# A change to a kernel

A Trainium2 kernel in raw Bass. Each change is traced through the code before it is run; then its result is given, and at the end why.

## The inputs

From the reference program:

~~~python
kernel_name = 'mk_gnn_resnorm_d2_gnn_r8_3d297f'
~~~

The reference program's inputs, by name, type and shape:

~~~text
x: float32 [6250, 256]
src: int32 [100000]
dst: int32 [100000]
L0_gnn_Wq: float32 [256, 256]
L0_gnn_Wk: float32 [256, 256]
L0_gnn_Wv: float32 [256, 256]
L0_gnn_ln_g: float32 [256]
L0_gnn_ln_b: float32 [256]
L0_gnn_W1: float32 [256, 1024]
L0_gnn_b1: float32 [1024]
L0_gnn_prelu_alpha: float32 [1024]
L0_gnn_W2: float32 [1024, 256]
L0_gnn_b2: float32 [256]
L1_gnn_W: float32 [256, 256]
L1_gnn_b: float32 [256]
~~~

## The kernel

This version passes the check below. Parts that the changes do not touch are left out, as marked.

~~~python
from contextlib import ExitStack
import concourse.bass as bass
from concourse import mybir
ALU = mybir.AluOpType
ACT = mybir.ActivationFunctionType
AX = mybir.AxisListType
F32 = mybir.dt.float32
BF16 = mybir.dt.bfloat16
I32 = mybir.dt.int32
P = 128
N_NODES, F, HEADS = 6250, 256, 8
DH = F // HEADS
# ... lines 13 to 18 left out
WINS = -(-N_NODES // P)
# ... lines 20 to 23 left out
TROWS = 112
TPR = -(-TILES // TROWS)
TILES_PAD = TROWS * TPR
GS = 4
RING = 4
LAP = GS * RING
assert LAP * HEADS == P
SLOTS = -(-(TILES + WINS - 1) // (2 * LAP)) * 2 * LAP
SLOTS_TAB = -(-SLOTS // P) * P
SC = SLOTS_TAB // P
LAPS = SLOTS // LAP
AW = F + HEADS + 1
RW = F + AW
ENDS = 2 * LAP + 1
assert SLOTS % (2 * LAP) == 0 and SLOTS_TAB >= SLOTS + LAP and TILES_PAD >= TILES
# ... lines 39 to 55 left out
def build(nc, x, xT, edges, wqkv, ln_g, ln_b, w1, b1, alpha, w2, b2, wT, bl, out):
    with ExitStack() as top:
# ... lines 58 to 68 left out
        e.iota_f = e.sb("iota_f", [P, P], F32, top)
        e.ident_f = e.sb("ident_f", [P, P], F32, top)
# ... lines 71 to 74 left out
        with ExitStack() as life:
            e.head_eq = e.sb("head_eq", [P, P], F32, life)
            e.slot_sel = e.sb("slot_sel", [P, LAP], F32, life)
            e.apart = e.sb("apart", [P, LAPS, 2, ENDS], BF16, life)
            e.goes_on = e.sb("goes_on", [P, LAPS], F32, life)
            e.first_loc = e.sb("first_loc", [P, LAPS], F32, life)
# ... lines 81 to 100 left out
def build_tables(nc, e):
    with ExitStack() as ctx:
# ... lines 103 to 109 left out
        own = e.sb("own", [WINS, SLOTS_TAB], F32, ctx)
# ... lines 111 to 123 left out
        own_key = e.sb("own_key", [P, 2, SLOTS_TAB // LAP], F32, ctx)
# ... lines 125 to 142 left out
        def _(pool):
            pool.wait_ge(tab_d, 14)
            pool.wait_ge(ed_out, 16)
            for c in range(SC):
                pool.indirect_dma_start(out=got[:, c, :], out_offset=None, in_=e.edge_rows[:, :],
                                        in_offset=bass.IndirectOffsetOnAxis(ap=tile_i[:, c:c + 1], axis=0)
                                        ).then_inc(rows_in, 16)
        @block.vector
        def _(dve):
# ... lines 152 to 163 left out
            step(dve.tensor_tensor(wcol[:, 2:3], wcol[:, 1:2], wcol[:, 0:1], ALU.subtract))
# ... lines 165 to 167 left out
            step(dve.tensor_tensor(wcol[:, 5:6], wcol[:, 0:1], wcol[:, 3:4], ALU.subtract))
            step(dve.tensor_scalar(begun[:], e.slot_row[:], wcol[:, 3:4], None, ALU.is_ge))
            step(dve.tensor_scalar(ended[:], e.slot_row[:], wcol[:, 4:5], None, ALU.is_ge))
            step(dve.tensor_tensor(own[:], begun[:], ended[:], ALU.subtract))
# ... lines 172 to 175 left out
            step(dve.tensor_scalar(win_base[:], ps_s[:, SC:2 * SC], float(P), None, ALU.mult))
            dve.wait_ge(rows_in, 16 * SC)
            step(dve.tensor_tensor(loc_f[:], got[:, :, P:2 * P],
                                   win_base[:].unsqueeze(2).to_broadcast([P, SC, P]), ALU.subtract))
            step(dve.tensor_scalar(in_lo[:], loc_f[:], 0.0, None, ALU.is_ge))
            step(dve.scalar_tensor_tensor(in_both[:], loc_f[:], float(P), in_lo[:], ALU.is_lt, ALU.mult))
            step(dve.tensor_scalar(node1[:], got[:, :, P:2 * P], 1.0, None, ALU.add))
            step(dve.tensor_tensor(key[:], node1[:], in_both[:], ALU.mult))
            step(dve.tensor_copy(src_f[:], got[:, :, 0:P]))
            step(dve.tensor_tensor(e.cut[:, :, 1:P], key[:, :, 1:P], key[:, :, 0:P - 1], ALU.not_equal))
            step(dve.tensor_scalar(e.cut[:, :, 1:P], e.cut[:, :, 1:P], -BIG, None, ALU.mult))
            step(dve.tensor_tensor(end_diag[:], e.ident_f[:].unsqueeze(1).unsqueeze(1).to_broadcast([P, 2, SC, P]),
                                   key[:, :, P - 1::1 - P].rearrange("p c e -> p e c").unsqueeze(3).to_broadcast(
                                       [P, 2, SC, P]), ALU.mult))
# ... lines 190 to 194 left out
            for c in range(SC):
                dve.wait_ge(tab_pe, 6 + c)
                step(dve.tensor_copy(e.src_idx[:, c * P:(c + 1) * P], ps_t[:, c % 4, 0, :]))
                step(dve.tensor_scalar(e.neg_loc[:, c * P:(c + 1) * P], ps_t[:, c % 4, 1, :], -1.0, None, ALU.mult))
            step(dve.tensor_copy(e.ident_b[:], e.ident_f[:]))
            step(dve.tensor_reduce(e.slot_sel[:], e.ident_f[:].rearrange("p (h s) -> p s h", s=LAP),
# ... lines 201 to 204 left out
            step(dve.tensor_tensor(picked[:].rearrange("p e (l s) -> p e l s", s=LAP),
                                   end_key[:].rearrange("p e (l s) -> p e l s", s=LAP),
                                   e.slot_sel[:].unsqueeze(1).unsqueeze(1).to_broadcast([P, 2, SLOTS_TAB // LAP, LAP]),
                                   ALU.mult))
            step(dve.tensor_reduce(own_key[:], picked[:].rearrange("p e (l s) -> p e l s", s=LAP), AX.X, ALU.add))
            step(dve.memset(e.apart[:, 0, :, ENDS - 1:ENDS], 1.0))
            for side in range(2):
                mine = own_key[:, 1 - side, 0:LAPS].unsqueeze(2)
                for end in range(2):
                    step(dve.tensor_tensor(e.apart[:, :, side, end * LAP:(end + 1) * LAP],
                                           end_key[:, end, 0:SLOTS].rearrange("p (l s) -> p l s", s=LAP),
                                           mine.to_broadcast([P, LAPS, LAP]), ALU.not_equal))
                step(dve.tensor_tensor(e.apart[:, 1:LAPS, side, ENDS - 1:ENDS],
                                       end_key[:, 0, LAP - 1:SLOTS - 1:LAP].unsqueeze(2), mine[:, 1:LAPS],
                                       ALU.not_equal))
            step(dve.tensor_scalar(e.goes_on[:].unsqueeze(2), e.apart[:, :, 0, ENDS - 1:ENDS], 0.0, None,
                                   ALU.is_equal))
            step(dve.tensor_scalar(e.apart[:], e.apart[:], -BIG, None, ALU.mult))
            step(dve.tensor_scalar(first_win[:], e.win_at[:, 0:SLOTS:LAP], -float(P), -1.0, ALU.mult, ALU.add))
            step(dve.tensor_tensor(e.first_loc[:], end_key[:, 1, 0:SLOTS:LAP], first_win[:], ALU.add))
        @block.tensor
        def _(pe):
# ... lines 227 to 237 left out
            for c in range(SC):
                pe.matmul(ps_s[:, c:c + 1], own[:, c * P:(c + 1) * P], wcol[:, 5:6], start=True, stop=True)
# ... lines 240 to 252 left out
            for c in range(SC):
                if c >= 4:
                    pe.wait_ge(tab_d, 26 + 2 * (c - 3))
                pe.transpose(ps_t[:, c % 4, 0, :], src_f[:, c, :], e.ident_f[:])
                pe.transpose(ps_t[:, c % 4, 1, :], loc_f[:, c, :], e.ident_f[:]).then_inc(tab_pe, 1)
def sort_edges(nc, e):
    with ExitStack() as ctx:
        unsorted_at = e.sb("unsorted_at", [1, 1], I32, ctx)
        ones = e.sb("s_ones", [P, P], F32, ctx)
        earlier = e.sb("earlier", [P, P], F32, ctx)
# ... lines 263 to 314 left out
        def _(sp):
            reg = flag_of(sp)
            with sp.If_ne(reg, 0):
                for n in range(2):
                    with sp.Fori(0, T) as t:
                        sp.wait_ge(tile_free, t + (n * T + 1))
                        sp.dma_start(pair_i[:], e.edges[bass.ds(t, 1), :].rearrange("o (c p) -> p (o c)", p=P),
                                     allow_slow_non_contiguous=True).then_inc(tile_in, 16)
                        sp.dma_start(row_i[:], e.edges[bass.ds(t, 1), P:2 * P].to_broadcast([P, P])
# ... lines 324 to 329 left out
        def _(pool):
            reg = flag_of(pool)
            with pool.If_ne(reg, 0):
# ... lines 333 to 342 left out
                pool.affine_select(ident[:], ones[:], [[-1, P]], ALU.is_equal, 0.0, base=0,
                                   channel_multiplier=1).then_inc(s_consts, 1)
                with pool.Fori(0, T) as t:
                    pool.wait_ge(to_made, t + 1)
                    pool.sem_inc(send_turns, 1)
                    pool.indirect_dma_start(out=e.sorted_pairs[:, :],
                                            out_offset=bass.IndirectOffsetOnAxis(ap=to_i[:, 0:1], axis=0),
# ... lines 350 to 354 left out
        def _(dve):
# ... lines 356 to 366 left out
            def make_hots(n, t, step):
# ... lines 368 to 371 left out
                step(dve.tensor_tensor(hot_win[:], reached[:, 0:WINS_PAD], reached[:, 1:WINS_PAD + 1], ALU.subtract))
                step(dve.tensor_reduce(win_no[:], reached[:, 1:WINS_PAD + 1], AX.X, ALU.add))
                step(dve.scalar_tensor_tensor(loc[:], win_no[:], -float(P), dst_f[:], ALU.mult, ALU.add))
                step(dve.tensor_scalar(hot_loc[:], node_in[:], loc[:, 0:1], None, ALU.is_equal))
                dve.sem_inc(hots_made, 1)
            with dve.If_ne(reg, 0):
# ... lines 378 to 392 left out
                step(dve.tensor_tensor(wins_sum[:], wins_sum[:], ps_pick[:, 0:WINS_PAD], ALU.subtract))
                step(dve.tensor_tensor(place[:], wins_sum[:], ps_turn[:, 0:WINS_PAD], ALU.add))
                dve.sem_inc(places_made, 1)
                with dve.Fori(0, T) as t:
# ... lines 397 to 402 left out
                    step(dve.tensor_tensor(picked[:], hot_win[:], ps_pick[:, 0:WINS_PAD], ALU.mult))
                    step(dve.tensor_reduce(at[:, 0:1], picked[:], AX.X, ALU.add))
                    step(dve.tensor_scalar(same[:], row_f[:], dst_f[:, 0:1], None, ALU.is_equal))
                    step(dve.tensor_tensor(same_earlier[:], same[:], earlier[:], ALU.mult))
# ... lines 407 to 442 left out
def project(nc, e):
    assert WINS_PAD % (2 * QB) == 0 and Q_SCALE == 2.0 ** -4
    with ExitStack() as ctx:
# ... lines 446 to 465 left out
        def _(sp):
            def load(i, b):
                wait(sp, projected, (2 * i + b - 1) * QB)
                sp.dma_start(xt[:, b], xT_v[:, :, bass.ds((2 * i + b) * (QB * P), QB * P)]).then_inc(xt_in[b], 16)
            def store(i, b):
                sp.wait_ge(kv_copied, (2 * i + b + 1) * QB)
                sp.dma_start(kv_v[:, bass.ds((2 * i + b) * QB, QB), :], kv_sb[:, b]).then_inc(kv_stored[b], 16)
            def lap(i, last):
                for b in range(2):
                    store(i, b)
                    if not last:
# ... lines 477 to 487 left out
        def _(pool):
# ... lines 489 to 496 left out
            pool.iota(e.iota_f[:], [[1, P]], base=0, channel_multiplier=0,
                      allow_small_or_imprecise_dtypes=True).then_inc(consts, 1)
            pool.memset(e.ident_f[:], 0.0).then_inc(consts, 1)
# ... lines 500 to 504 left out
            pool.affine_select(e.ident_f[:], e.ident_f[:], [[-1, P]], ALU.not_equal, 1.0, base=0,
                               channel_multiplier=1).then_inc(consts, 1)
            pool.affine_select(e.head_eq[:].rearrange("p (h s) -> p h s", s=LAP),
                               e.head_eq[:].rearrange("p (h s) -> p h s", s=LAP),
                               [[-LAP, HEADS], [0, LAP]], ALU.is_ge, 0.0, base=0,
                               channel_multiplier=1).then_inc(consts, 1)
            pool.wait_ge(consts, 12)
            pool.affine_select(e.head_eq[:].rearrange("p (h s) -> p h s", s=LAP),
                               e.head_eq[:].rearrange("p (h s) -> p h s", s=LAP),
                               [[LAP, HEADS], [0, LAP]], ALU.is_ge, 0.0, base=LAP - 1,
# ... lines 515 to 517 left out
        def _(pe):
            def lap(i, last):
# ... lines 520 to 536 left out
        def _(act):
            def lap(i, last):
# ... lines 539 to 547 left out
        def _(dve):
            def lap(i, last):
                for t in range(2 * QB):
                    done = 2 * QB * i + t
                    dve.wait_ge(projected, done + 1)
                    dve.tensor_scalar(e.q_all[:, bass.ds(done * F, F)], ps_q[:, t % 2, 0:F], Q_SCALE, None,
                                      ALU.mult).then_inc(q_kept, 1)
            def mark_falls():
# ... lines 556 to 561 left out
                last = TROWS - 1
# ... lines 563 to 567 left out
                step(dve.tensor_tensor(falls[0:last, 0, 0:1], tile_next[0:last, 0:1], dst[0:last, TPR - 1, P - 1:P],
# ... lines 569 to 582 left out
def following(i, par, by):
    return (i + (par + by) // 2, (par + by) % 2)
# ... lines 585 to 587 left out
def edge_attention(nc, e):
    with ExitStack() as ctx:
# ... lines 590 to 593 left out
        score = e.sb("score", [P, 2, HEADS, LAP], F32, ctx)
        below = e.sb("below", [P, HEADS, LAP], F32, ctx)
# ... lines 596 to 602 left out
        drop = e.sb("drop", [P, 2], F32, ctx)
        node_hot = e.sb("node_hot", [P, P], F32, ctx)
        head_drop = e.sb("head_drop", [P, HEADS], F32, ctx)
        rescale = e.sb("rescale", [P, HEADS], F32, ctx)
        ps_hot = e.ps("ps_hot", [P, 2, GS, P], BF16, ctx)
        ps_lap = e.ps("ps_lap", [P, 512], F32, ctx)
# ... lines 609 to 632 left out
        drop_exp = e.sem("drop_exp")
        m_made = e.sem("m_made")
        m_turned = e.sem("m_turned")
        below_made = e.sem("below_made")
        exps_put = e.sem("exps_put")
        drop_rows_made = e.sem("drop_rows_made")
        node_dropped = e.sem("node_dropped")
        rescale_d = e.sem("rescale_d")
# ... lines 641 to 649 left out
        def weigh(eng, par, g):
            rows = kv[:, par, g, :, F:2 * F].rearrange("p j (h d) -> p j h d", d=DH)
            exps = kv[:, par, g, :, 2 * F:2 * F + HEADS].unsqueeze(3).to_broadcast([P, GS, HEADS, DH])
            return eng.tensor_tensor(rows, rows, exps, ALU.mult)
        @block.sync
        def _(sp):
            def turn(i, par, left):
                wait(sp, m_made, 2 * i + par - 1)
                for h in range(HEADS):
                    sp.dma_start(cut[h * LAP:(h + 1) * LAP, par, :],
                                 e.cut_rows[bass.ds((2 * i + par) * LAP, LAP), :]).then_inc(cut_in[par], 16)
            edge_laps(sp, turn)
        @block.gpsimd
        def _(pool):
            def weigh_last(i, par):
                pool.wait_ge(exps_put, 2 * i + par + 1)
                pool.sem_inc(pool_turns, 1)
                weigh(pool, par, RING - 1).then_inc(last_weighed, 1)
            def turn(i, par, left):
                if not isinstance(i, int) or i > 0:
                    weigh_last(i - 1, par)
                for g in range(RING):
                    n = group_no(i, par, g)
                    pool.wait_ge(staged, 2 * i + par + 1)
                    wait(pool, summed, GS * (n - 2 * RING + 1))
                    pool.sem_inc(pool_turns, 1)
                    for j in range(GS):
                        pool.indirect_dma_start(out=kv[:, par, g, j, 0:2 * F], out_offset=None, in_=e.kv_rows[:, :],
                                                in_offset=bass.IndirectOffsetOnAxis(ap=e.stage[:, par, g, j:j + 1],
                                                                                    axis=0)
                                                ).then_inc(rows_in[par][g], 16)
            edge_laps(pool, turn)
            weigh_last(LAPS // 2 - 1, 0)
            weigh_last(LAPS // 2 - 1, 1)
        @block.scalar
        def _(act):
            def stage_lap(i, par):
                for g in range(RING):
                    wait(act, rows_in[par][g], 16 * GS * i)
                act.sem_inc(act_turns, 1)
                act.activation(e.stage[:, par].rearrange("p g j -> p (g j)"),
                               e.src_idx[:, bass.ds((2 * i + par) * LAP, LAP)], ACT.Copy).then_inc(staged, 1)
            def make_hot(i, par, g, hot, far, made, free_sem, free_value):
                n = group_no(i, par, g)
                wait(act, free_sem, free_value)
                act.sem_inc(act_turns, 1)
                for j in range(GS):
                    ins = act.activation(hot[:, g % 2, j, :], e.iota_f[:], ACT.Abs,
                                         bias=e.neg_loc[:, bass.ds(n * GS + j, 1)])
                ins.then_inc(far, 1)
                act.wait_ge(far, n + 1)
                act.activation(hot[:, g % 2], hot[:, g % 2], ACT.Relu, bias=1.0, scale=-1.0).then_inc(made, 1)
            def hot_for_score(i, par, g):
                make_hot(i, par, g, hot_s, s_far, hot_s_made, hot_turned, group_no(i, par, g) - 1)
            def hot_for_sum(i, par, g):
                make_hot(i, par, g, hot_m, m_far, hot_m_made, summed, GS * (group_no(i, par, g) - 1))
            def copy_turned(i, par, g):
                n = group_no(i, par, g)
                act.wait_ge(hot_turned, n + 1)
                wait(act, q_picked, 2 * (n - 1))
                act.activation(hot_t[:, g % 2], ps_hot[:, g % 2], ACT.Copy).then_inc(hot_t_copied, 1)
            def exps(i, par):
                lap = 2 * i + par
                act.wait_ge(dropped, lap + 1)
                act.activation(drop[:, 1:2], drop[:, 0:1], ACT.Exp).then_inc(drop_exp, 1)
                act.wait_ge(below_made, lap + 1)
                act.activation(kv[:, par].rearrange("p g j w -> p (g j) w")[:, :, 2 * F:2 * F + HEADS],
                               below[:].rearrange("p h s -> p s h"), ACT.Exp).then_inc(exps_put, 1)
            def turn(i, par, left):
                if left > 1:
                    stage_lap(*following(i, par, 2))
                for g in range(RING):
                    after = RING * (left + 1) - 1 - g
                    if after >= 8:
                        hot_for_score(*ahead(i, par, g, 8))
                    if after >= 7:
                        copy_turned(*ahead(i, par, g, 7))
                    if after >= 1:
                        hot_for_sum(*ahead(i, par, g, 1))
                if left:
                    exps(*following(i, par, 1))
            stage_lap(0, 0)
            stage_lap(0, 1)
            hot_for_score(0, 0, 0)
            for n in range(7):
                hot_for_score(*ahead(0, 0, n, 1))
                copy_turned(*ahead(0, 0, n, 0))
            hot_for_sum(0, 0, 0)
            act.wait_ge(cleared, 2)
            exps(0, 0)
            edge_laps(act, turn)
        @block.vector
        def _(dve):
            regs = [dve.alloc_register(f"sum_win{j}") for j in range(GS)]
            lap_reg = dve.alloc_register("lap_win")
            LAP_STEPS = 6
            def multiply_half(i, par, g, half):
                if half == 0:
                    dve.wait_ge(rows_in[par][g], 16 * GS * (i + 1))
                dve.wait_ge(q_picked, 2 * group_no(i, par, g) + half + 1)
                rows = kv[:, par, g, 2 * half:2 * half + 2, 0:F]
                dve.tensor_tensor(rows, rows, ps_q[:, half], ALU.mult).then_inc(multiplied, 1)
            def score_group(i, par, g):
                n = group_no(i, par, g)
                if g == 0:
                    wait(dve, below_made, 2 * i + par - 1)
                dve.wait_ge(multiplied, 2 * n + 2)
                dve.tensor_reduce(score[:, par, :, g * GS:(g + 1) * GS].rearrange("p h j -> p j h"),
                                  kv[:, par, g, :, 0:F].rearrange("p j (h d) -> p j h d", d=DH),
                                  AX.X, ALU.add).then_inc(scored, 1)
            def weigh_group(i, par, g):
                if g == 0:
                    dve.wait_ge(exps_put, 2 * i + par + 1)
                weigh(dve, par, g).then_inc(weighed, 1)
            def add_slot(i, par, g, j):
                n = group_no(i, par, g)
                if j == 0:
                    dve.reg_load(regs, e.win_at[0:1, bass.ds(n * GS, GS)])
                win = dve.snap(regs[j], min_val=0, max_val=WINS_PAD - 1)
                dve.wait_ge(summed, GS * n + j + 1)
                wait(dve, added, GS * n + j)
                dst = e.acc[:, bass.ds(win * AW, AW)]
                dve.tensor_tensor(dst, dst, ps_sum[:, j, 0:AW], ALU.add).then_inc(added, 1)
            def own_ends(i, par):
                lap = 2 * i + par
                dve.wait_ge(cut_in[par], 16 * HEADS * (i + 1))
                dve.wait_ge(score_turned, lap + 1)
                dve.tensor_tensor_scan(run[:], cut[:, par, 0:P], turned_score, -BIG, ALU.add,
                                       ALU.max).then_inc(lap_d, 1)
                dve.tensor_tensor_scan(run_b[:, ::-1], cut[:, par, P:0:-1], turned_score[:, ::-1], -BIG, ALU.add,
                                       ALU.max).then_inc(lap_d, 1)
            def spread_own(i, par):
                dve.wait_ge(lap_d, LAP_STEPS * (2 * i + par) + 2)
                dve.tensor_scalar(spread[:, 0:LAP], e.slot_sel[:], run[:, P - 1:P], None,
                                  ALU.mult).then_inc(lap_d, 1)
                dve.tensor_scalar(spread[:, LAP:2 * LAP], e.slot_sel[:], run_b[:, 0:1], None,
                                  ALU.mult).then_inc(spread_made, 1)
            def candidates(i, par):
                lap = 2 * i + par
# ... lines 789 to 794 stand in the diff
            def maxima(i, par):
                lap = 2 * i + par
                dve.wait_ge(lap_d, LAP_STEPS * lap + 5)
                dve.tensor_tensor_scan(run[:], cut[:, par, 0:P], turned_score, end_max[:, 0:1], ALU.add,
                                       ALU.max).then_inc(lap_d, 1)
                dve.scalar_tensor_tensor(drop[:, 0:1], all_ends[:, ENDS - 1:ENDS], end_max[:, 0:1],
                                         e.goes_on[:, bass.ds(lap, 1)], ALU.subtract, ALU.mult).then_inc(dropped, 1)
                dve.wait_ge(lap_d, LAP_STEPS * lap + 6)
                dve.tensor_tensor_scan(top_m[:, ::-1], cut[:, par, P:0:-1], run[:, ::-1], end_max[:, 1:2], ALU.add,
                                       ALU.max).then_inc(m_made, 1)
            def keep_last(i, par):
# ... lines 806 to 823 stand in the diff
                dve.tensor_scalar(rescale[:], node_drop, 1.0, None, ALU.add).then_inc(rescale_d, 1)
            def bring_down(i, par):
                lap = 2 * i + par
                dve.reg_load(lap_reg, e.win_at[0:1, bass.ds(lap * LAP, 1)])
                win = dve.snap(lap_reg, min_val=0, max_val=WINS_PAD - 1)
                dve.wait_ge(rescale_d, RESCALE_STEPS * lap + 3)
                wait(dve, added, LAP * lap)
                sums = e.acc[:, bass.ds(win * AW, F)].rearrange("p (h d) -> p h d", d=DH)
                dve.tensor_tensor(sums, sums, rescale[:].unsqueeze(2).to_broadcast([P, HEADS, DH]),
                                  ALU.mult).then_inc(rescale_d, 1)
                exps = e.acc[:, bass.ds(win * AW + F, HEADS)]
                dve.tensor_tensor(exps, exps, rescale[:], ALU.mult).then_inc(rescale_d, 1)
            def turn(i, par, left):
                nxt = following(i, par, 1)
                last = RING - 1
                for g in range(RING):
                    far = g > 0 and RING * (left + 1) - 1 - g >= RING + 1
                    if g > 0:
                        if left:
                            score_group(*nxt, g)
# ... lines 844 to 852 stand in the diff
                    if far:
                        multiply_half(*ahead(i, par, g, RING + 1), 1)
                    if g == 0:
                        bring_down(i, par)
                    else:
                        if left and g == last:
                            spread_own(*nxt)
# ... lines 860 to 865 stand in the diff
                        add_slot(i, par, g - 1, 3)
                if left:
                    candidates(*nxt)
                add_slot(i, par, last, 0)
                if left:
                    ends_max(*nxt)
                add_slot(i, par, last, 1)
# ... lines 873 to 888 stand in the diff
            for g in range(RING):
                multiply_half(0, 0, g, 0)
                multiply_half(0, 0, g, 1)
                score_group(0, 0, g)
            own_ends(0, 0)
            multiply_half(0, 1, 0, 0)
            spread_own(0, 0)
            multiply_half(0, 1, 0, 1)
            candidates(0, 0)
            ends_max(0, 0)
# ... lines 899 to 906 stand in the diff
        def _(pe):
            regs = [pe.alloc_register(f"pick_win{j}") for j in range(GS)]
            def turn_hot(i, par, g):
                n = group_no(i, par, g)
                pe.wait_ge(hot_s_made, n + 1)
                wait(pe, hot_t_copied, n)
                for j in range(GS):
                    mm = pe.transpose(ps_hot[:, g % 2, j, :], hot_s[:, g % 2, j, :], e.ident_b[:])
                mm.then_inc(hot_turned, 1)
            def pick_half(i, par, g, half):
                n = group_no(i, par, g)
                if half == 0:
                    pe.reg_load(regs, e.win_at[0:1, bass.ds(n * GS, GS)])
                    pe.wait_ge(hot_t_copied, n + 1)
                wait(pe, multiplied, 2 * n + half - 1)
                for j in range(2 * half, 2 * half + 2):
                    win = pe.snap(regs[j], min_val=0, max_val=WINS_PAD - 1)
                    mm = pe.matmul(ps_q[:, half, j % 2, :], hot_t[:, g % 2, j, :],
                                   e.q_all[:, bass.ds(win * F, F)], start=True, stop=True)
                mm.then_inc(q_picked, 1)
            def sum_group(i, par, g):
                n = group_no(i, par, g)
                pe.wait_ge(hot_m_made, n + 1)
                if g < RING - 1:
                    pe.wait_ge(weighed, (2 * i + par) * (RING - 1) + g + 1)
                else:
                    pe.wait_ge(last_weighed, 2 * i + par + 1)
                for j in range(GS):
                    wait(pe, added, GS * (n - 1) + j + 1)
                    pe.matmul(ps_sum[:, j, 0:AW], hot_m[:, g % 2, j, :], kv[:, par, g, j, F:RW],
                              start=True, stop=True).then_inc(summed, 1)
            def turn_score(i, par):
                lap = 2 * i + par
                pe.wait_ge(scored, RING * (lap + 1))
                wait(pe, below_made, lap)
                pe.transpose(turned_score, score[:, par].rearrange("p h s -> p (h s)"), e.ident_f[:]).then_inc(score_turned, 1)
            def spread_ends(i, par):
                pe.wait_ge(spread_made, 2 * i + par + 1)
                pe.matmul(all_ends, e.head_eq[:], spread[:], start=True, stop=True).then_inc(ends_spread, 1)
            def turn_m(i, par):
                lap = 2 * i + par
                pe.wait_ge(m_made, lap + 1)
                pe.transpose(turned_m, top_m[:], e.ident_f[:]).then_inc(m_turned, 1)
            def drop_nodes(i, par):
                pe.wait_ge(drop_rows_made, 2 * i + par + 1)
                pe.matmul(node_drop, node_hot[:], head_drop[:], start=True, stop=True).then_inc(node_dropped, 1)
            def turn(i, par, left):
                nxt = following(i, par, 1)
                for g in range(RING):
                    after = RING * (left + 1) - 1 - g
                    if left and g == RING - 1:
                        turn_score(*nxt)
                    if g > 0 and after >= 6:
                        pick_half(*ahead(i, par, g, 6), 0)
                    if left and g == RING - 1:
                        spread_ends(*nxt)
                    if g > 0 and after >= 6:
                        pick_half(*ahead(i, par, g, 6), 1)
                    if after >= 7:
                        turn_hot(*ahead(i, par, g, 7))
# ... lines 967 to 977 stand in the diff
            for n in range(6):
                if n == RING + 1:
                    turn_score(0, 0)
                    spread_ends(0, 0)
                for half in range(2):
# ... lines 983 to 990 stand in the diff
    with ExitStack() as ctx:
        r_buf = e.sb("r_buf", [P, RING, GS, F], F32, ctx)
        hot = e.sb("hot", [P, 2, GS, P], F32, ctx)
        ps_sum = e.ps("ps_mean", [P, 2, GS, 512], F32, ctx)
        staged = e.sem("r_staged")
        rows_in = [e.sem(f"r_rows_in{g}") for g in range(RING)]
        pool_turns = e.sem("r_pool_turns")
        act_turns = e.sem("r_act_turns")
        cleared = e.sem("r_cleared")
        far = e.sem("r_far")
        hot_made = e.sem("r_hot_made")
        summed = e.sem("r_summed")
        added = e.sem("r_added")
        block = ctx.enter_context(nc.Block())
        @block.gpsimd
        def _(pool):
            def lap(i, last):
                for g in range(RING):
                    n = i * RING + g
                    pool.wait_ge(staged, n + 1)
                    wait(pool, summed, GS * (n - RING + 1))
                    pool.sem_inc(pool_turns, 1)
                    for j in range(GS):
                        pool.indirect_dma_start(out=r_buf[:, g, j, :], out_offset=None, in_=e.x1_rows[:, :],
                                                in_offset=bass.IndirectOffsetOnAxis(ap=e.stage[:, 0, g, j:j + 1],
                                                                                    axis=0)
                                                ).then_inc(rows_in[g], 16)
            laps(pool, lap, LAPS)
        @block.scalar
        def _(act):
            def stage_group(i, g):
                act.activation(e.stage[:, 0, g, :], e.src_idx[:, bass.ds(i * LAP + g * GS, GS)],
                               ACT.Copy).then_inc(staged, 1)
            def lap(i, last):
                for g in range(RING):
                    n = i * RING + g
                    wait(act, summed, GS * (n - 1))
                    act.sem_inc(act_turns, 1)
                    for j in range(GS):
                        ins = act.activation(hot[:, g % 2, j, :], e.iota_f[:], ACT.Abs,
                                             bias=e.neg_loc[:, bass.ds(n * GS + j, 1)])
                    ins.then_inc(far, 1)
                    act.wait_ge(far, n + 1)
                    act.activation(hot[:, g % 2], hot[:, g % 2], ACT.Relu, bias=1.0, scale=-1.0).then_inc(hot_made, 1)
                    if g == 0:
                        wait(act, rows_in[RING - 1], 16 * GS * i)
                        act.sem_inc(act_turns, 1)
                        stage_group(i, RING - 1)
                    elif not last:
                        act.wait_ge(rows_in[g - 1], 16 * GS * (i + 1))
                        act.sem_inc(act_turns, 1)
                        stage_group(i + 1, g - 1)
            for g in range(RING - 1):
                stage_group(0, g)
            laps(act, lap, LAPS)
        @block.vector
        def _(dve):
            regs = [dve.alloc_register(f"mean_win{j}") for j in range(GS)]
            def lap(i, last):
                for g in range(RING):
                    n = i * RING + g
                    dve.reg_load(regs, e.win_at[0:1, bass.ds(n * GS, GS)])
                    for j in range(GS):
                        win = dve.snap(regs[j], min_val=0, max_val=WINS_PAD - 1)
                        dve.wait_ge(summed, GS * n + j + 1)
                        wait(dve, added, GS * n + j)
                        dst = e.acc[:, bass.ds(win * AW, F)]
                        dve.tensor_tensor(dst, dst, ps_sum[:, g % 2, j, 0:F], ALU.add).then_inc(added, 1)
            dve.memset(e.acc[:], 0.0).then_inc(cleared, 1)
            dve.wait_ge(cleared, 1)
            laps(dve, lap, LAPS)
        @block.tensor
        def _(pe):
            def lap(i, last):
                for g in range(RING):
                    n = i * RING + g
                    pe.wait_ge(rows_in[g], 16 * GS * (i + 1))
                    pe.wait_ge(hot_made, n + 1)
                    wait(pe, added, GS * (n - 1))
                    for j in range(GS):
# ... lines 1071 to 1085 left out
def node_ffn(nc, e):
    with ExitStack() as ctx:
# ... lines 1088 to 1132 left out
        def sums(n, nw):
            return e.acc[:, bass.ds(2 * n * AW, nw * AW)].rearrange("p (w a) -> p w a", a=AW)
# ... lines 1135 to 1137 left out
        def _(sp):
            def body(n, par, nw, nxt, nxt2):
                wait(sp, rst_made, n - 1)
                sp.dma_start(x1_s[:, bass.ds(2 * n, nw), :], x_v[:, bass.ds(2 * n, nw), :]).then_inc(x_ld[par], 16)
# ... lines 1142 to 1150 left out
        def _(pool):
# ... lines 1152 to 1156 left out
            def body(n, par, nw, nxt, nxt2):
# ... lines 1158 to 1160 left out
                pool.dma_start(x1_v[:, bass.ds(2 * n, nw), :], x1_s[:, bass.ds(2 * n, nw), :]).then_inc(x1_out, 16)
# ... lines 1162 to 1166 left out
        def _(dve):
            STEPS = 28
            def period(n, post_nw, mid_nw, pre_nw, par):
# ... lines 1170 to 1177 left out
                def prelu(chunks):
                    for hc in chunks:
                        if mid_nw:
# ... lines 1181 to 1183 left out
                            dve.scalar_tensor_tensor(hid[:, 1 - par, hc, 0:mid_nw * P], relu_n[:, hc, 0:mid_nw * P],
                                                     neg[:, 1, hc:hc + 1], relu_p[:, hc, 0:mid_nw * P],
                                                     ALU.mult, ALU.add).then_inc(hid_made, 1)
# ... lines 1187 to 1199 left out
                if pre_nw:
                    need(z_at)
                    h_at = step(dve.tensor_tensor(h.rearrange("p w (h d) -> p w h d", d=DH),
                                                  a[:, :, 0:F].rearrange("p w (h d) -> p w h d", d=DH),
                                                  zr[:, 0:pre_nw].unsqueeze(3).to_broadcast([P, pre_nw, HEADS, DH]),
                                                  ALU.mult))
# ... lines 1206 to 1210 left out
                if pre_nw:
                    dve.wait_ge(x_ld[par], 8 * (n + 2 - par) + 16)
                    need(h_at)
                    h_at = step(dve.tensor_tensor(h, h, x1_s[:, bass.ds(2 * (n + 2), pre_nw), :], ALU.add))
# ... lines 1215 to 1230 left out
                for row, w, m in both:
                    row_at = step(dve.scalar_tensor_tensor(row[:, w, :], row[:, w, :], mv[:, m, 0:1], rows[:, 0, :],
                                                           ALU.subtract, ALU.mult))
                dve.wait_ge(std_ready, n + 3)
                own = roots_of(post_nw, pre_nw)
                step(dve.reciprocal(mv[:, own, 3:4], mv[:, own, 2:3]))
# ... lines 1237 to 1241 left out
                for row, w, m in both:
                    if row is second:
                        y_at = step(dve.scalar_tensor_tensor(row[:, w, :], row[:, w, :], mv[:, m, 3:4], rows[:, 1, :],
                                                             ALU.mult, ALU.add))
                    else:
                        ins = dve.scalar_tensor_tensor(rst[:, par, w, :], row[:, w, :], mv[:, m, 3:4], rows[:, 1, :],
                                                       ALU.mult, ALU.add)
                if pre_nw:
                    ins.then_inc(rst_made, 1)
                if post_nw:
                    need(y_at)
                    y_at = step(dve.tensor_tensor(y, y, x1_s[:, bass.ds(2 * (n - 1), post_nw), :], ALU.add))
# ... lines 1254 to 1271 left out
                if post_nw:
                    need(y_at)
                    for w in range(post_nw):
                        ins = dve.tensor_scalar(x1_s[:, bass.ds(2 * (n - 1) + w, 1), :].rearrange("p w f -> p (w f)"),
                                                y[:, w, :], mv3[:, w, 0:1], mv3[:, w, 3:4], ALU.subtract, ALU.mult)
# ... lines 1277 to 1280 left out
            def body(n, par, nw, nxt, nxt2):
                first_one = isinstance(n, int) and n == 0
                period(n, 0 if first_one else 2, nxt, nxt2, par)
            dve.wait_ge(par_in, 16 * 7)
            dve.tensor_scalar(neg[:], cols[:], -1.0, None, ALU.mult).then_inc(neg_made, 1)
# ... lines 1286 to 1296 left out
        def _(act):
# ... lines 1298 to 1307 left out
            def period(n, post_nw, mid_nw, pre_nw, par):
                if mid_nw:
                    relus(n + 1, mid_nw, range(0, HC // 2))
                own = roots_of(post_nw, pre_nw)
                act.wait_ge(var_ready, n + 3)
                act.activation(mv[:, own, 2:3], mv[:, own, 1:2], ACT.Sqrt, bias=e.eps_col[:]).then_inc(std_ready, 1)
# ... lines 1314 to 1323 left out
            def body(n, par, nw, nxt, nxt2):
                first_one = isinstance(n, int) and n == 0
                if nxt or not isinstance(n, int) or n < PAIRS - 1:
                    period(n, 0 if first_one else 2, nxt, nxt2, par)
# ... lines 1328 to 1334 left out
        def _(pe):
            pe.wait_ge(par_in, 16 * 7)
            def turn(n, par, nw):
                pe.wait_ge(rst_made, n + 1)
                wait(pe, rst_copied, n)
                for w in range(nw):
                    for c in range(FC):
                        mm = pe.transpose(ps_tr[:, c, w * P:(w + 1) * P],
                                          rst[:, par, w, c * P:(c + 1) * P], e.ident_f[:])
# ... lines 1344 to 1352 left out
            def body(n, par, nw, nxt, nxt2):
                if nxt:
                    first_product(n + 1, 1 - par, nxt)
# ... lines 1356 to 1368 left out
def node_out(nc, e):
    with ExitStack() as ctx:
# ... lines 1371 to 1398 left out
        def _(sp):
            sp.dma_start(wt_sb[:], e.wT.rearrange("(c p) n -> p c n", p=P)).then_inc(par_in, 16)
            sp.dma_start(bl_row[:, 0, :], e.bl.to_broadcast([P, F])).then_inc(par_in, 16)
            def body(n, par, nw, nxt, nxt2):
                sp.wait_ge(res_made, n + 1)
                if nw == 2:
                    sp.dma_start(out_v[:, bass.ds(2 * n, 2), :], res[:, par]).then_inc(res_out[par], 16)
# ... lines 1406 to 1412 left out
        def _(dve):
            STEPS = 9
            def period(n, par, nw, prev_nw):
# ... lines 1416 to 1430 left out
                if nw:
                    dve.wait_ge(y_read, n + 1)
                    y_at = step(dve.scalar_tensor_tensor(y[:, par, 0:nw], y[:, par, 0:nw], 0.0,
                                                         x1_s[:, bass.ds(2 * n, nw), :], ALU.max, ALU.add))
                if prev_nw:
                    need(rec_at)
                    wait(dve, res_out[1 - par], 8 * (n - 1 - (1 - par)))
                    for w in range(prev_nw):
                        ins = dve.tensor_scalar(res[:, 1 - par, w, :], y[:, 1 - par, w, :], mv[:, 1 - par, w, 0:1],
                                                mv[:, 1 - par, w, 3:4], ALU.subtract, ALU.mult)
# ... lines 1441 to 1452 left out
            def body(n, par, nw, nxt, nxt2):
# ... lines 1454 to 1458 left out
        def _(act):
            def take_mean(n, par, nw):
                wait(act, mean_turned, n - 1)
                act.sem_inc(mean_turns, 1)
                for w in range(nw):
                    ins = act.activation(mean[:, par, w, :], e.acc[:, bass.ds((2 * n + w) * AW, F)], ACT.Copy,
                                         scale=e.cnt_rec[:, bass.ds(2 * n + w, 1)])
# ... lines 1466 to 1471 left out
            def body(n, par, nw, nxt, nxt2):
                if nxt2:
                    take_mean(n + 2, par, nxt2)
                if nxt:
                    copy_turned(n + 1, 1 - par, nxt)
# ... lines 1477 to 1484 left out
        def _(pe):
            pe.wait_ge(par_in, 32)
            def turn(n, par, nw):
                pe.wait_ge(mean_made, n + 1)
                wait(pe, mean_copied, n - 1)
                for w in range(nw):
                    for c in range(FC):
                        mm = pe.transpose(ps_tr[:, par, c, w * P:(w + 1) * P], mean[:, par, w, c * P:(c + 1) * P],
                                          e.ident_f[:])
                mm.then_inc(mean_turned, 1)
            def body(n, par, nw, nxt, nxt2):
                if nxt:
                    turn(n + 1, 1 - par, nxt)
# ... lines 1498 to 1542 left out
~~~

## The check

Each version is built for the chip and then run in the instruction-level simulator with its race detector on. The run must end, and the outputs must be finite and agree with the reference within bounds. A version can fail by a data race, a semaphore race, a deadlock, NaN or inf, wrong values, a read of memory that it has not written, or a refusal by the build. The simulator fills memory that was never written with NaN and refuses most reads of bytes that still belong to an earlier tile.

## Change 1, to the kernel above

~~~diff
--- before.py
+++ after.py
@@ -789,6 +789,8 @@
                 dve.wait_ge(ends_spread, lap + 1)
                 dve.tensor_tensor(cand[:], e.apart[:, bass.ds(lap, 1)].rearrange("p l a b -> p (l a) b"),
                                   all_ends.unsqueeze(1).to_broadcast([P, 2, ENDS]), ALU.add).then_inc(lap_d, 1)
+                dve.tensor_scalar(node_hot[:], e.iota_f[:], e.first_loc[:, bass.ds(lap, 1)], None,
+                                  ALU.is_equal).then_inc(rescale_d, 1)
             def ends_max(i, par):
                 dve.wait_ge(lap_d, LAP_STEPS * (2 * i + par) + 4)
                 dve.tensor_reduce(end_max[:], cand[:], AX.X, ALU.max).then_inc(lap_d, 1)
@@ -806,18 +808,16 @@
                 dve.wait_ge(m_made, 2 * i + par + 1)
                 dve.tensor_tensor(spread[:, ENDS - 1:ENDS], top_m[:, P - 1:P], e.slot_sel[:, LAP - 1:LAP],
                                   ALU.mult).then_inc(rescale_d, 1)
+            def drop_rows(i, par):
+                dve.wait_ge(drop_exp, 2 * i + par + 1)
+                own = e.ident_f[:, 0:P:LAP]
+                dve.scalar_tensor_tensor(head_drop[:], own, drop[:, 1:2], own, ALU.mult,
+                                         ALU.subtract).then_inc(drop_rows_made, 1)
             def take_maxima(i, par):
-                lap = 2 * i + par
-                dve.wait_ge(m_turned, lap + 1)
+                dve.wait_ge(m_turned, 2 * i + par + 1)
                 dve.tensor_tensor(below[:].rearrange("p h s -> p (h s)"),
                                   score[:, par].rearrange("p h s -> p (h s)"),
                                   turned_m, ALU.subtract).then_inc(below_made, 1)
-                dve.tensor_scalar(node_hot[:], e.iota_f[:], e.first_loc[:, bass.ds(lap, 1)], None,
-                                  ALU.is_equal).then_inc(rescale_d, 1)
-                dve.wait_ge(drop_exp, lap + 1)
-                own = e.ident_f[:, 0:P:LAP]
-                dve.scalar_tensor_tensor(head_drop[:], own, drop[:, 1:2], own, ALU.mult,
-                                         ALU.subtract).then_inc(drop_rows_made, 1)
             RESCALE_STEPS = 5
             def take_rescale(i, par):
                 dve.wait_ge(node_dropped, 2 * i + par + 1)
@@ -844,9 +844,7 @@
                         add_slot(i, par, g - 1, 0)
                     if far:
                         multiply_half(*ahead(i, par, g, RING + 1), 0)
-                    if g == 0:
-                        take_rescale(i, par)
-                    else:
+                    if g > 0:
                         if left and g == last:
                             own_ends(*nxt)
                         add_slot(i, par, g - 1, 1)
@@ -860,6 +858,8 @@
                         add_slot(i, par, g - 1, 2)
                     if g < last:
                         weigh_group(i, par, g)
+                    elif left > 1:
+                        score_group(*following(i, par, 2), 0)
                     if g == 0:
                         dve.wait_ge(rescale_d, RESCALE_STEPS * (2 * i + par) + 5)
                     else:
@@ -873,16 +873,17 @@
                 if left:
                     maxima(*nxt)
                 if left > 1:
-                    score_group(*following(i, par, 2), 0)
                     multiply_half(*following(i, par, 2), 1, 0)
                 if left:
+                    drop_rows(*nxt)
                     keep_last(*nxt)
                 add_slot(i, par, last, 2)
                 if left:
                     take_maxima(*nxt)
+                    take_rescale(*nxt)
+                add_slot(i, par, last, 3)
                 if left > 1:
                     multiply_half(*following(i, par, 2), 1, 1)
-                add_slot(i, par, last, 3)
             dve.memset(kv[:, :, :, :, RW - 1:RW], 1.0).then_inc(cleared, 1)
             dve.memset(spread[:], 0.0).then_inc(cleared, 1)
             dve.wait_ge(cleared, 2)
@@ -899,8 +900,10 @@
             maxima(0, 0)
             score_group(0, 1, 0)
             multiply_half(0, 1, 1, 0)
+            drop_rows(0, 0)
             keep_last(0, 0)
             take_maxima(0, 0)
+            take_rescale(0, 0)
             multiply_half(0, 1, 1, 1)
             edge_laps(dve, turn)
         @block.tensor
@@ -967,11 +970,9 @@
                     sum_group(i, par, g)
                 if left:
                     turn_m(*nxt)
+                    drop_nodes(*nxt)
                 if left > 1:
                     pick_half(*following(i, par, 2), 2, 0)
-                if left:
-                    drop_nodes(*nxt)
-                if left > 1:
                     pick_half(*following(i, par, 2), 2, 1)
             pe.wait_ge(cleared, 2)
             turn_hot(0, 0, 0)
@@ -983,8 +984,8 @@
                     pick_half(*ahead(0, 0, n, 0), half)
                 turn_hot(*ahead(0, 0, n, 1))
             turn_m(0, 0)
+            drop_nodes(0, 0)
             pick_half(0, 1, 2, 0)
-            drop_nodes(0, 0)
             pick_half(0, 1, 2, 1)
             edge_laps(pe, turn)
 def edge_mean(nc, e):
~~~

### Trace

1. Hunks in order.
   - `candidates` gains the `node_hot` write (iota_f, first_loc), incrementing `rescale_d`.
   - New `drop_rows` takes the `drop_exp` wait, the `head_drop` write and `drop_rows_made` out of `take_maxima`. `take_maxima` keeps the `m_turned` wait, the read of `turned_m` and `below_made`.
   - Vector `turn`: `take_rescale` leaves g == 0.
   - `score_group(following 2, 0)` moves into the g == last trip.
   - The tail becomes `drop_rows`, `keep_last`, `add_slot(last, 2)`, `take_maxima`, `take_rescale`, `add_slot(last, 3)`, `multiply_half`.
   - Vector prologue: `drop_rows(0,0)` before `keep_last`, `take_rescale(0,0)` after `take_maxima`.
   - PE `turn` and prologue: `drop_nodes` directly after `turn_m`, before the two `pick_half` calls.

2. Does the `rescale_d` count still match `RESCALE_STEPS = 5`? Per lap the increments are node_hot 1, keep_last 2, `rescale` 3, then two in `bring_down`. Lap 0: `bring_down` waits for 3, and the g == 0 wait is for 5. Lap 1: node_hot 6, keep_last 7, rescale 8, and `bring_down` waits for 5+3 = 8. All the incrementers are Vector instructions in that order. The last lap has left = 0 and adds only its own 4th and 5th. The count closes.

3. Can `node_hot` be overwritten while PE still reads it? `drop_nodes(L)` ends with `node_dropped`. `take_rescale(L)` waits for L+1 at the end of turn L-1, and `candidates(L+1)` runs in turn L. The same wait protects `head_drop`. For the read side, `drop_nodes` waits for `drop_rows_made`, incremented by a Vector instruction several places after the node_hot write, with waits such as `lap_d` and `m_made` between them. `keep_last`'s `m_made` wait comes after `drop_rows`, but `maxima`'s `lap_d` + 5 and + 6 waits precede it, on instructions issued after node_hot. The Skill's GPSIMD-free queues (ScalarE, VectorE) are strict FIFO. No fault is found here.

4. Is `rescale` safe? `bring_down(L)` reads it at g == 0 of turn L and the wait for 5L+5 follows. `take_rescale(L+1)` writes it at the end of that turn. This closes.

5. Is the earlier `score_group` legal? In turn L at g = 3 the `far` calls `ahead(.., 5)` produce group 4L+8, which is group 0 of lap L+2, halves 0 and 1. `far` needs 4(left+1)-4 >= 5, so left >= 2, matching `left > 1`. Both halves precede the new `elif`. `wait(dve, below_made, L+1)` is met by `take_maxima(L)` in turn L-1, so `score[:, par]` is free. `scored` still reaches 4(L+2) through group 3 of lap L+1 first, which is what `turn_score(L+1)` needs.

6. Can the prologue deadlock? Vector's `drop_rows(0,0)` waits for `drop_exp` 1.
   - ACT reaches `exps(0,0)` after `copy_turned` of group 6, needing `hot_turned` 7 and `q_picked` 10.
   - PE picks group 5 after `multiplied` 9 and 10, which Vector issues before `candidates`, and then turns group 6.
   - `dropped` 1 comes from `maxima(0,0)`, earlier on Vector. So `drop_exp` arrives.
   - PE's `turn_m` needs `m_made` 1 and `drop_nodes` needs `drop_rows_made` 1; both are Vector instructions ahead of `take_maxima`. No cycle.

7. Can a middle turn L deadlock? ACT's exps(L+1) follows `hot_for_sum` of group 4L+4, needing `summed` 4(4L+3). PE sums group 4L+2 once group 4L+1 is added, done at g = 2. `copy_turned` of 4L+10 needs `q_picked` 2(4L+9), done by PE at g = 2, and `turn_hot` of 4L+10 at g = 3. That turn follows the picks of group 4L+9, whose `multiplied` 8L+18 is issued by Vector at g = 3. PE's later `pick_half` of group 4L+10 half 0 needs `multiplied` 8L+19, issued before `drop_rows`; half 1 needs 8L+20, issued after `take_rescale`, which does not wait for that pick. At left = 1 and left = 0 the calls are dropped in pairs (`turn_m`/`drop_nodes` against `take_maxima`/`take_rescale`). No cycle.

8. Which PSUM bank do `turned_m` and `node_drop` occupy? Their defining lines are left out. `ps_hot` is 2·4·128·2 = 2048 bytes, one bank. `ps_lap` is [P, 512] F32, one bank. `ps_q[:, half, j % 2, :]` with 256 fp32 is 2 KiB per half, two banks. `ps_sum[:, j, 0:265]` for four j is 1060 bytes each, and each matmul output must sit in one bank; the sibling `ps_mean` is shaped `[.., GS, 512]`, four banks. That makes 8 of 8. The views `turned_score` (128), `all_ends` (33), `turned_m` (128) and `node_drop` (8) total 297 columns and fit `ps_lap`, whose name and size are for exactly these. They share one bank.

9. Are all accesses of that bank still ordered between PE and Vector?
   - `turn_score` waits for `below_made` and `scored`, after `take_rescale`'s read of the preceding lap.
   - `spread_ends` waits for `spread_made`, which follows both `own_ends` scans through `lap_d` + 2.
   - `turn_m` waits for `m_made`, after the last reads of `turned_score` and `all_ends`.
   - `drop_nodes` waits only for `drop_rows_made`. Before the change, that increment came from an instruction after `take_maxima`'s subtract, so the read of `turned_m` preceded the write of `node_drop`. Now `drop_rows` is ahead of `keep_last` and `take_maxima`.

10. First occurrence, lap 0. Vector issues `drop_rows(0,0)`, giving `drop_rows_made` = 1, then `keep_last`, then waits for `m_turned` 1. PE ends `turn_m(0,0)`, raising `m_turned` to 1, and its next instruction `pe.matmul(node_drop, ...)` waits for `drop_rows_made` 1, independent of the subtract. Both the Vector read of `turned_m` and the PE write of `node_drop` are then free with nothing between them. No wait on `below_made` stands before the matmul. Both cover all 128 partitions, so every quadrant meets. Disjoint columns do not help: the Trainium skill's PSUM page says TensorE writing and VectorE reading one bank × quadrant raises `PSUM_COLLISION` even at different addresses. The same pair recurs in every turn with left >= 1.

11. Does `start=True` harm values? It clears written bits, not data, and `turned_m` is already complete, so the bytes would stay. The fault is the unordered bank access, not arithmetic.

12. Weighing: semaphore counts, SBUF reuse and progress all close. The remaining fault is the `ps_lap` bank shared by `take_maxima`'s read and `drop_nodes`' write. It is met in the prologue at lap 0, with both instructions released at about the same moment. The forecast is a PSUM bank conflict reported as a data race; the residual doubt is the unprinted view definitions.

Verdict before the run: it fails with a data race (chance of passing: 8 in 100).

### Result

The version failed with a data race.

~~~text
PsumBankConflict: PSUM bank conflict (core 0): PE WRITE(ps_lap) and the earlier DVE READ(ps_lap) both use PSUM bank 1, partitions 0-31, and nothing orders them: the earlier instruction is DVE instruction #147 and engine PE is only synchronized with DVE instructions through #145.
Prior Instruction I-2714 : DVE TensorTensor wait:S[m_turned]>=1 out=[dt.float32@below_set:[[128, 128], [1, 128]]] in=[dt.float32@score_set:[[256, 128], [1, 128]], dt.float32@ps_lap_set+128:[[512, 128], [1, 128]]] op=AluOpType.subtract  update:S[below_made]++1
Current Instruction I-4774 :  PE Matmult wait:S[drop_rows_made]>=1 out=[dt.float32@ps_lap_set+384:[[512, 128], [1, 8]]] in=[dt.float32@head_drop_set:[[8, 128], [1, 8]], dt.float32@node_hot_set:[[128, 128], [1, 128]]] start_tensor_calc=True stop_tensor_calc=True tile_size=(128, 128) tile_position=(0, 0)  update:S[node_dropped]++1
~~~

## Trying a fix

Steps 9 and 10 found this. PE instruction I-4774 writes `node_drop` at `ps_lap` column 384 after `drop_rows_made` only, while DVE #147 (I-2714) reads `turned_m` at column 128 of the same PSUM bank 1. PE is synchronized only through #145. `drop_nodes` must also wait for that lap's `below_made`; both its call sites then gain the order.

~~~diff
--- before.py
+++ after.py
@@ -953,4 +953,5 @@
             def drop_nodes(i, par):
                 pe.wait_ge(drop_rows_made, 2 * i + par + 1)
+                pe.wait_ge(below_made, 2 * i + par + 1)
                 pe.matmul(node_drop, node_hot[:], head_drop[:], start=True, stop=True).then_inc(node_dropped, 1)
             def turn(i, par, left):
~~~

The subtract increments `below_made`, so the matmul can start only after the read. The new wait closes no cycle: `take_maxima` needs `m_turned`, which PE raises before `drop_nodes`, and the preceding `add_slot` needs sums already issued. The next increment of `below_made` follows the next `turn_m`, behind this wait, so no semaphore race is expected. Counts stay unchanged. The small doubt is a second fault hidden by the early stop, or a left-out line. Chance of passing: 90 in 100.

The patched version passed the check.

The run confirms that waiting on `below_made` orders `node_drop`'s write after the subtract, at both call sites of `drop_nodes`, and the check found no second fault; the patched version was not run on a chip. The patch cures the fault. It gives up the overlap of the matmul with the subtract and keeps the rest of the change. No run tested the other hunks alone.

## Why change 1 failed

The deciding rule comes from the Trainium skill's PSUM page: two engines must be ordered per bank and 32-partition quadrant, whatever the columns. Before the change, `drop_rows_made` was incremented at the end of `take_maxima`, so that count also covered the read.

A chip can be harmed too when the accesses overlap (not run): the skill page gives `PSUM_COLLISION`, status 1004 and mostly wrong data for the colliding reader, here `below`.

The trace in hindsight. The forecast before the first run was right; steps 9 and 10 decided it, and the try built on them.

Step 7 says "At left = 1 and left = 0 the calls are dropped in pairs". The guards are `if left:`, so at left = 1 all four calls still run and only left = 0 drops them. Its finding of no cycle is unaffected, and the patched version ran to the end.

Step 3 names `m_made` among the waits between the `node_hot` write and the increment of `drop_rows_made`. The only Vector wait on it, in `keep_last`, comes after `drop_rows`, as the step's next sentence says; the `lap_d` waits in `maxima` do stand between, and its finding holds.

Step 8 rested on left-out view definitions and inferred the shape of `ps_sum`. Its "four banks" fits only the last two dimensions of `ps_mean`; the whole `[P, 2, GS, 512]` tile fills eight. The message settles the doubt for `turned_m` and `node_drop`: both lie in `ps_lap`, bank 1. It does not show where `all_ends` lies.

To carry over. When an instruction that signals another engine is moved ahead of a PSUM read or write, check whether its increment was also what ordered that access before the other engine's access to the same bank and quadrant, disjoint columns included.
